# A change to a kernel

A Trainium2 kernel in Tile. Each change is traced through the code before it is run; then its result is given, and at the end why.

## The inputs

The reference program's inputs, by name, type and shape:

~~~text
x: float32 [32, 128, 128]
ctx_1024: float32 [32, 128, 128]
L0_attn_qn_w: float32 [128]
L0_attn_qn_b: float32 [128]
L0_attn_q_w: float32 [128, 128]
L0_attn_q_b: float32 [128]
L0_attn_kvn_w: float32 [128]
L0_attn_kvn_b: float32 [128]
L0_attn_kv_w: float32 [128, 256]
L0_attn_kv_b: float32 [256]
L0_attn_out_w: float32 [128, 128]
L0_attn_out_b: float32 [128]
L0_attn_ln_w: float32 [8]
L0_attn_ln_b: float32 [8]
L0_attn_rh_w: float32 [128, 1]
L0_attn_rh_b: float32 [1]
L0_xattn_w_kv: float32 [128, 2048]
L0_xattn_w_q: float32 [128, 1024]
L0_xattn_w_out1: float32 [1024, 128]
L0_xattn_w_out2: float32 [128, 128]
L0_xattn_gamma: float32 [128]
L0_ffn_router_weight: float32 [16, 128]
L0_ffn_e_bias: float32 [16]
L0_ffn_gate_w: float32 [16, 64, 128]
L0_ffn_up_w: float32 [16, 64, 128]
L0_ffn_down_w: float32 [16, 128, 64]
L0_ffn_sh_gate_w: float32 [128, 128]
L0_ffn_sh_up_w: float32 [128, 128]
L0_ffn_sh_down_w: float32 [128, 128]
L1_attn_w_qkv: float32 [384, 128]
L1_attn_w_out: float32 [128, 128]
L1_attn_sorf_signs: float32 [16, 4, 3, 64]
L1_attn_sorf_scales: float32 [16, 4, 64]
L1_xattn_w_q: float32 [128, 128]
L1_xattn_b_q: float32 [128]
L1_xattn_w_k: float32 [128, 128]
L1_xattn_b_k: float32 [128]
L1_xattn_w_v: float32 [128, 128]
L1_xattn_b_v: float32 [128]
L1_xattn_w_o: float32 [128, 128]
L1_xattn_b_o: float32 [128]
L1_ffn_gate_w: float32 [16, 128]
L1_ffn_expert_bias: float32 [16]
L1_ffn_w1: float32 [16, 128, 128]
L1_ffn_w2: float32 [16, 128, 128]
L1_ffn_w3: float32 [16, 128, 128]
L1_ffn_sw1: float32 [128, 128]
L1_ffn_sw2: float32 [128, 128]
L1_ffn_sw3: float32 [128, 128]
~~~

## The kernel

This version passes the check below. Parts that the changes do not touch are left out, as marked.

~~~python
from contextlib import ExitStack, contextmanager
import numpy as np
import concourse.bass as bass
import concourse.tile as tile
from concourse import mybir
from concourse._compat import with_exitstack
F32 = mybir.dt.float32
I32 = mybir.dt.int32
AF = mybir.ActivationFunctionType
ALU = mybir.AluOpType
AX = mybir.AxisListType
B, S, D = 32, 128, 128
T = B * S
GB = 4
GT = GB * S
NG = T // GT
NH, HD = 16, 8
XC, XD = 8, 64
E = 16
BIG = 1e30
def _constants():
# ... lines 22 to 42 left out
    scale = np.power(f4(10.0), np.linspace(0.0, mel, 4, dtype=f4) / f4(2595.0)) - f4(1.0)
# ... lines 44 to 145 left out
def _spans(pieces):
    out, at = {}, 0
# ... lines 148 to 158 left out
def general_decoder(ctx: ExitStack, tc: tile.TileContext, ins, spans, out: bass.AP):
    nc = tc.nc
    res = ctx.enter_context(tc.tile_pool(name="res", bufs=1))
    st = ctx.enter_context(tc.tile_pool(name="st", bufs=4))
    psum = ctx.enter_context(tc.tile_pool(name="psum", bufs=1, space=bass.MemoryType.PSUM))
    def sm(shape, name):
        return psum.tile(shape, F32, name=name, tag="sm", bufs=3)
    def sc(shape, name):
        return psum.tile(shape, F32, name=name, tag="sc", bufs=5)
# ... lines 168 to 182 left out
    W0X = load("w0x", nc.sync, "wide")
# ... lines 184 to 186 left out
    W1X = load("w1x", nc.sync)
# ... lines 188 to 194 left out
    def ring(n, shape, name, fill):
        tiles = [res.tile(shape, F32, name=f"{name}{k}") for k in range(n)]
        for t in tiles:
            fill(t)
        turn = [0]
# ... lines 200 to 215 left out
        for _ in range(3):
# ... lines 217 to 224 left out
    def centered(wk, src):
        pc = sm([128, GT], "pc")
        mm(pc, lhsT=K["center"], rhs=src, start=True, stop=True)
        xc = wk.tile([128, GT], F32, name="xc", bufs=2)
        nc.scalar.copy(xc, pc)
        sq = wk.tile([128, GT], F32, name="sq", bufs=2)
        nc.scalar.activation(sq, pc, AF.Square)
        return xc, sq
    def variance(sq, nb, eps, extra=0):
# ... lines 234 to 239 left out
    def layernorm(wk, src, dst):
        xc, sq = centered(wk, src)
        _, ve = variance(sq, GB, 1e-5)
        r = st.tile([128, GB], F32, name="r")
        rsqrt(r, ve)
        pr = spread(r, GB, "pr")
        nc.vector.tensor_tensor(dst, xc, pr, ALU.mult)
# ... lines 247 to 259 left out
    def add_projected(g, w, aT, bias):
        po = sm([128, GT], "proj")
        mm(po, lhsT=w, rhs=aT, start=True, stop=True)
# ... lines 263 to 275 left out
    def grouped(head, per=GB):
        made = {}
# ... lines 278 to 283 left out
    def attention8(wk, head, w_v, bv, scale, finish):
        made, aTs = grouped(head), {}
        quarters = [slice(32 * c, 32 * c + 32) for c in range(4)]
        def shifts(u, _):
            g, b = divmod(u, GB)
            tok = bass.ts(b, S)
            _, q, _, _, kb = made(u)
# ... lines 291 to 300 left out
        def weights(u, mb):
            g, b = divmod(u, GB)
            tok = bass.ts(b, S)
            src, _, qb, k, _ = made(u)
            ps = [sc([128, 4, S], "scores") for _ in quarters]
            for p, rows in zip(ps, quarters):
                mm(p, lhsT=ones[rows, :], rhs=mb[rows], start=True, stop=False)
            for p, rows in zip(ps, quarters):
                mm(p, lhsT=k[rows, tok], rhs=qb[rows, :, tok], start=False, stop=True)
            es = []
            for p in ps:
                es.append(wk.tile([128, 4, S], F32, name="e", bufs=8))
                nc.scalar.activation(es[-1], p, AF.Exp, scale=scale)
            return es, values8(src, w_v, b)
        def average(u, made_):
            g, b = divmod(u, GB)
            es, v = made_
            po = sm([128, NH, HD + 1], "po")
            for h in range(NH):
                mm(po[:, h, :], lhsT=es[h // 4][:, h % 4, :], rhs=v[:, h, :], start=True, stop=True)
            rec = st.tile([128, NH], F32, name="rec16")
# ... lines 322 to 332 left out
    def l0_attn():
        wk = phase("l0a")
        scale = 1.0 / float(np.sqrt(HD))
# ... lines 336 to 353 left out
        def head(g):
            xc, sq = centered(wk, x[g])
# ... lines 356 to 360 left out
            rad = st.tile([128, GB], F32, name="rad")
# ... lines 362 to 364 left out
            rad2 = st.tile([128, GB], F32, name="rad2")
# ... lines 366 to 376 left out
            heads = []
            for n, name in ((0, "q"), (2, "k")):
# ... lines 379 to 389 left out
                pc = sm([128, GT], "pc8")
# ... lines 391 to 393 left out
                ysq = wk.tile([128, GT], F32, name="sq", bufs=2)
# ... lines 395 to 435 left out
    def l0_xattn():
        wk = phase("l0x")
        scale = float(XD**-0.5)
        HB = 2
        HT = HB * S
        o2m = st.tile([128, 1], F32, name="o2m")
        nc.vector.tensor_reduce(o2m, W0X["o2"], AX.X, ALU.add)
        nc.vector.tensor_scalar(o2m, o2m, -1.0 / 128, None, ALU.mult)
        o2c = wk.tile([128, 128], F32, name="o2c", bufs=1)
        nc.vector.tensor_scalar(o2c, W0X["o2"], o2m, None, ALU.add)
        normed = {}
        def head(u):
            g, half = divmod(u, GB // HB)
            if half == 0:
                normed[g] = wk.tile([128, GT], F32, name="h", bufs=2)
# ... lines 451 to 471 left out
        made, aTs = grouped(head, HB), {}
# ... lines 473 to 490 left out
        def weights(u, mb):
            tok = bass.ts(u % HB, S)
            qT, kT = made(u)
            es = []
            for n in range(2):
                ps = [sc([128, 4, S], f"scores{r}") for r in range(2)]
                for p, rows in zip(ps, halves):
                    mm(p, lhsT=ones[rows, :], rhs=mb[rows, bass.ts(n, 4), :], start=True, stop=False)
                for c in range(4):
                    for p, rows in zip(ps, halves):
                        cc = 4 * n + c
                        mm(p[:, c, :], lhsT=kT[rows, cc, tok], rhs=qT[rows, cc, tok], start=False, stop=(c == 3))
                for p in ps:
                    es.append(wk.tile([128, 4, S], F32, name="e", bufs=8))
                    nc.scalar.activation(es[-1], p, AF.Exp, scale=scale)
            v = v65()
            for n in range(2):
                ps = sm([128, XC, XD], "pval")
                mm(
                    ps,
                    lhsT=cx[u // GB][:, bass.ts(u % GB, S)],
                    rhs=W0X["v"][:, bass.ts(n, 512)],
                    start=True,
                    stop=True,
                )
                (nc.scalar.copy if n else nc.vector.tensor_copy)(v[:, bass.ts(n, XC), 0:XD], ps)
            return es, v
        def average(u, made_):
            es, v = made_
            a = wk.tile([128, XC, 2, XD], F32, name="ax", bufs=2)
            for n in range(2):
                for r in range(2):
                    po = sm([128, 4, XD + 1], "po")
# ... lines 524 to 531 left out
                    rec = st.tile([128, 4], F32, name="rec4")
# ... lines 533 to 536 left out
            if u % HB == 0:
                aTs[u // HB] = wk.tile([128, XC, HT], F32, name="aT", bufs=1)
# ... lines 539 to 548 left out
        def finish(w, aT):
            g, half = divmod(w, GB // HB)
            cols = bass.ts(half, HT)
            po = sm([128, HT], "po1")
            for c in range(XC):
                mm(
                    po,
                    lhsT=W0X["o1"][:, bass.ts(c, 128)],
                    rhs=aT[:, c, :],
                    start=(c == 0),
                    stop=(c == XC - 1),
                )
            o1 = wk.tile([128, HT], F32, name="o1", bufs=2)
            nc.scalar.activation(o1, po, AF.Relu)
            pc = sm([128, HT], "po2")
            mm(pc, lhsT=o2c, rhs=o1, start=True, stop=True)
            yc = wk.tile([128, HT], F32, name="yc2", bufs=2)
            nc.scalar.copy(yc, pc)
            ysq = wk.tile([128, HT], F32, name="ysq2", bufs=2)
            nc.scalar.activation(ysq, pc, AF.Square)
            _, ve = variance(ysq, HB, 1e-5)
            r = st.tile([128, HB], F32, name="r2")
            rsqrt(r, ve)
            pr = spread(r, HB, "pr2")
            nc.vector.scalar_tensor_tensor(yc, yc, P["gamma"], pr, ALU.mult, ALU.mult)
            nc.vector.tensor_tensor(x[g][:, cols], x[g][:, cols], yc, ALU.add)
# ... lines 575 to 580 left out
        for _ in range(k):
# ... lines 582 to 596 left out
        for d, at in ((1, 0), (2, 3), (3, 5)):
# ... lines 598 to 633 left out
    def mixture(tag, W, route, per, last):
        wk = phase(tag)
# ... lines 636 to 639 left out
        hs = [wk.tile([128, GT], F32, name=f"hx{g}", bufs=1) for g in range(NG)]
# ... lines 641 to 656 left out
        def experts(g, comb):
# ... lines 658 to 660 left out
            cT = wk.tile([E, GT], F32, name="cT", bufs=2)
# ... lines 662 to 672 left out
                sg = wk.tile([128, GT], F32, name="sg", bufs=3)
# ... lines 674 to 690 left out
    def l1_attn():
        wk = phase("l1a")
# ... lines 693 to 731 left out
        def body(g, made):
# ... lines 733 to 740 left out
            for b in range(GB):
# ... lines 742 to 753 left out
                po = sm([128, NH, HD + 1], "po")
# ... lines 755 to 764 left out
            po = sm([128, GT], "proj")
# ... lines 766 to 768 left out
    def l1_xattn():
        wk = phase("l1x")
        scale = 1.0 / float(np.sqrt(HD))
        def head(g):
            h = wk.tile([128, GT], F32, name="h", bufs=2)
            layernorm(wk, x[g], h)
            heads = []
            for name, src in (("q", h), ("k", cx[g])):
                ps = sm([128, GT], "pqk")
                mm(ps, lhsT=W1X[name], rhs=src, start=True, stop=True)
                plain = wk.tile([128, GT], F32, name=name, bufs=2)
                nc.scalar.activation(plain, ps, AF.Identity, bias=P["b_" + name])
                by4 = wk.tile([128, 4, GT], F32, name=name + "b", bufs=2)
                for j in range(4):
                    eng = nc.vector if j % 2 else nc.gpsimd
                    eng.tensor_scalar(by4[:, j, :], plain, K["h_in_4"][:, j : j + 1], None, ALU.mult)
                heads += [plain, by4]
            return cx[g], *heads
        attention8(
            wk, head, W1X["v"], P["b_v"], scale, lambda g, aT: add_projected(g, W1X["o"], aT, P["b_o"])
        )
    phases, late = [], {}
    def phase(name):
        return phases[-1].enter_context(tc.tile_pool(name=name, bufs=2, reuse_waits="tile"))
# ... lines 793 to 807 left out
def fast_decoder(ctx: ExitStack, tc: tile.TileContext, ins, spans, out: bass.AP):
    nc = tc.nc
    res = ctx.enter_context(tc.tile_pool(name="res", bufs=1))
    st = ctx.enter_context(tc.tile_pool(name="st", bufs=4))
# ... lines 812 to 814 left out
    sm, sc, sums, quad = (of_psum(tag) for tag in ("sm", "sc", "sums", "quad"))
# ... lines 816 to 839 left out
    F = load("fast", nc.scalar)
    def load_wide(eng, *names):
        t = res.tile([128, sum(ins[n].shape[1] for n in names)], F32, name="wide")
        at, out = 0, []
# ... lines 844 to 848 left out
    (W0X, load_w0x), (W0F, load_w0f) = load_wide(nc.sync, "w0x", "w0f")
# ... lines 850 to 853 left out
    W1X = load("w1x", nc.sync)
# ... lines 855 to 869 left out
    def ring(pool, n, shape, name, fill):
        tiles = [pool.tile(shape, F32, name=f"{name}{k}", bufs=1) for k in range(n)]
        for t in tiles:
            fill(t)
        turn = [0]
# ... lines 875 to 888 left out
    def rsqrt(dst, src):
        n = src.shape[1]
        t = st.tile([128, n], F32, name=f"newton{n}", bufs=2)
        nc.vector.tensor_scalar(t.bitcast(I32), src.bitcast(I32), 1, None, ALU.logical_shift_right)
        nc.vector.tensor_scalar(dst.bitcast(I32), t.bitcast(I32), -1.0, float(0x5F3759DF), ALU.mult, ALU.add)
        for _ in range(3):
# ... lines 895 to 897 left out
    def power(src, add, exponent, name):
        t = st.tile(list(src.shape), F32, name=name)
        nc.gpsimd.tensor_scalar(t, src, add, None, ALU.add)
        nc.gpsimd.tensor_tensor(t, t, halves[exponent].to_broadcast(list(src.shape)), ALU.pow)
        return t
    def moments(src):
        n = src.shape[1]
        parts = st.tile([128, n, 6], F32, name=f"parts{n}")
        mv = st.tile([128, n, 2], F32, name=f"mv{n}")
        for b in range(n):
            nc.vector.bn_stats(parts[:, b, :], src[:, b, :])
            nc.vector.bn_aggr(mv[:, b, :], parts[:, b, :])
        return mv
    def normed(wk, g, mv, r):
        n = wk.tile([128, GB, D], F32, name="xn", bufs=2)
        for b in range(GB):
            eng = nc.gpsimd if b % 2 else nc.vector
            eng.tensor_scalar(n[:, b, :], x[g][:, b, :], mv[:, b, 0:1], r[:, b : b + 1], ALU.subtract, ALU.mult)
        return n
    def by_feature(n, dst, plus=None):
        pt = sm([128, GB, S], "pxn")
        for b in range(GB):
            nc.tensor.transpose(pt[:, b, :], n[:, b, :], ident)
        pt = pt.rearrange("p b s -> p (b s)")
        if plus is None:
# ... lines 923 to 931 stand in the diff
        ap = ap.unsqueeze(at)
        shape = list(ap.shape)
        shape[at] = n
# ... lines 935 to 938 left out
    def by_token(lhs, w, n=GB):
        po = sm([128, n, D], "proj")
        for b in range(n):
            mm(po[:, b, :], lhsT=lhs[:, bass.ts(b, S)], rhs=w, start=True, stop=True)
        return po
    def add_projected(g, w, aT):
        nc.vector.tensor_tensor(x[g], x[g], by_token(aT, w), ALU.add)
# ... lines 946 to 951 left out
    def steps(*stages):
        for s in range(max(at + every * n for _, at, every, n in stages)):
            for stage, at, every, n in stages:
                k, rest = divmod(s - at, every)
                if rest == 0 and 0 <= k < n:
                    stage(k)
    NU = NG * GB
    quarters = [slice(32 * c, 32 * c + 32) for c in range(4)]
    def attention8(wk, scale, made, w, checked=True):
        aTs, recs, es = {}, {}, {}
        AT_BUFS = 2 if checked else 1
        spread = with_ones(wk, 3)
        def weights(u):
            g, b = divmod(u, GB)
            tok = bass.ts(b, S)
            v, qb, k = made[g]
            v = spread(v[:, b])
            with in_a_row():
                ps = quad([128, 4, 4, S], "scores")
                for c, rows in enumerate(quarters):
                    mm(ps[:, c], lhsT=k[rows, tok], rhs=qb[rows, :, tok], start=True, stop=True)
            e = []
            es[u] = e, v
            for n in range(2):
                e.append(wk.tile([128, 8, S], F32, name="e", bufs=E_BUFS))
                nc.scalar.activation(e[-1], ps[:, bass.ts(n, 2)].rearrange("p c i s -> p (c i) s"), AF.Exp, scale=scale)
        def average(u):
            g, b = divmod(u, GB)
            e, v = es.pop(u)
            po = sm([128, 4, S], "sums")
# ... lines 982 to 984 left out
            if b == 0:
                aTs[g] = wk.tile([128, GT], F32, name="aT", bufs=AT_BUFS)
                recs[g] = wk.tile([128, GB, 4, 4], F32, name="rec16", bufs=2)
            tt = wk.tile([128, 4, 4, 32], F32, name="by_token", bufs=1)
            nc.vector.transpose(tt.rearrange("p i t r -> p (i t r)"), po.rearrange("p i s -> p (i s)"))
            rec = recs[g][:, b]
# ... lines 991 to 996 left out
            if checked and b == GB - 1:
                in_range(wk, recs.pop(g).rearrange("p b i t -> p (b i t)"))
        return weights, average, lambda g: add_projected(g, w, aTs.pop(g))
    def in_range(wk, rec):
        n = rec.shape[1]
        t = wk.tile([128, n], F32, name="in_range", bufs=1)
        nc.gpsimd.tensor_scalar(t, rec, 1e-25, 1e20, ALU.max, ALU.min)
        nc.gpsimd.tensor_tensor(t, t, rec, ALU.subtract)
        nc.gpsimd.tensor_tensor(off[:, 0:n], off[:, 0:n], t, ALU.add)
    def folded_bias(w, bv, b, name):
        p = sm([128, D], name)
        mm(p, lhsT=bv.to_broadcast([128, 128]), rhs=w, start=True, stop=True)
        t = res.tile([128, D], F32, name=name)
# ... lines 1010 to 1013 left out
    def l0_attn(wk):
        scale = 1.0 / float(np.sqrt(HD))
        NQ = 3 * D + 1
        raw = F["qkvr"]
        wf = wk.tile([128, NQ], F32, name="qk", bufs=12)
        nc.vector.tensor_scalar(wf[:, 0:D], raw[:, 0:D], P["qn_w"], None, ALU.mult)
        nc.vector.tensor_scalar(wf[:, D : 3 * D], raw[:, D : 3 * D], P["kvn_w"], None, ALU.mult)
        nc.vector.tensor_copy(wf[:, 3 * D :], raw[:, 3 * D :])
        pw = sm([128, NQ], "pw")
        mm(pw, lhsT=K["center"], rhs=wf, start=True, stop=False)
        mm(pw[:, 0:D], lhsT=P["qn_b"].to_broadcast([128, 128]), rhs=raw[:, 0:D], start=False, stop=False)
        mm(pw[:, D : 3 * D], lhsT=P["kvn_b"].to_broadcast([128, 128]), rhs=raw[:, D : 3 * D], start=False, stop=True)
        wc = wk.tile([128, NQ], F32, name="wc", bufs=1)
        nc.vector.tensor_tensor(wc, pw, F["qkvr_b"], ALU.add)
        share = wk.tile([128, 1], F32, name="share", bufs=1)
        nc.vector.memset(share, 1.0 / 128)
# ... lines 1030 to 1034 left out
        nc.vector.scalar_tensor_tensor(most[:, 0:1], P["ln_w"], 16.0 * scale / NH, P["ln_w"], ALU.mult, ALU.mult)
        nc.vector.scalar_tensor_tensor(most[:, 1:2], P["ln_b"], 2.0 * scale / NH, P["ln_b"], ALU.mult, ALU.mult)
        pm = sm([128, 2], "pmost")
        mm(pm, lhsT=ones, rhs=most, start=True, stop=True)
# ... lines 1039 to 1045 stand in the diff
            v2 = st.tile([128, GB], F32, name="v2")
            nc.gpsimd.tensor_tensor(v2, mv[:, :, 1], r1, ALU.mult)
            nc.gpsimd.tensor_tensor(v2, v2, r1, ALU.mult)
# ... lines 1049 to 1060 stand in the diff
            for b in range(GB):
                ps = sm([128, NQ], "qkvr")
                mm(ps, lhsT=h[:, bass.ts(b, S)], rhs=wc, start=True, stop=True)
                pairs = ps[:, 0 : 2 * D].rearrange("p (n h d) -> p n h d", n=2, d=2)
                t = wk.tile([128, 2, D // 2, 2], F32, name="rotsin", bufs=2)
                nc.vector.tensor_tensor(t, swapped(pairs), sin, ALU.mult)
                yb = y[:, b].rearrange("p n (h d) -> p n h d", d=2)
                nc.vector.tensor_tensor(yb, pairs, cos, ALU.mult)
# ... lines 1069 to 1090 stand in the diff
            rsqrt(f2.rearrange("p b h -> p (b h)"), f.rearrange("p b h -> p (b h)"))
# ... lines 1092 to 1098 stand in the diff
                for b in range(GB):
                    nc.tensor.transpose(pt[:, b, :], y[:, b, n, :], ident)
                turned.append(pt.rearrange("p b s -> p (b s)"))
            k = wk.tile([128, GT], F32, name="k", bufs=1)
            nc.vector.tensor_scalar(k, turned[1], P["ln_w"], P["ln_b"], ALU.mult, ALU.add)
            qb = wk.tile([128, 4, GT], F32, name="qb", bufs=1)
            for j in range(4):
                nc.scalar.activation(
# ... lines 1107 to 1121 stand in the diff
        def project(name, w):
            g, half = divmod(w, GB // HB)
            src = hs[g] if name == "q" else cx[g]
            made[name, w] = []
            for c in range(0, XC, 2):
                ps = sm([128, 2, HT], "pqk")
                for d in range(2):
                    mm(
                        ps[:, d, :],
                        lhsT=W0X[name][:, bass.ts(c + d, 128)],
                        rhs=src[:, bass.ts(half, HT)],
# ... lines 1133 to 1135 left out
                t = wk.tile([128, 2, HT], F32, name="qk", bufs=12)
# ... lines 1137 to 1140 left out
                made[name, w].append(t)
        def weights(u):
            w, b = divmod(u, HB)
            tok = bass.ts(b, S)
            e = []
            with in_a_row():
                ps = quad([128, 2, 2, 4, S], "xscores")
                for n in range(2):
                    for c in range(4):
                        for r, rows in enumerate(halves):
                            q, k = (made[i, w][2 * n + c // 2][rows, c % 2, tok] for i in "qk")
                            mm(ps[:, n, r, c, :], lhsT=k, rhs=q, start=True, stop=True)
# ... lines 1153 to 1159 stand in the diff
                    pv,
                    lhsT=cx[u // GB][:, bass.ts(u % GB, S)],
                    rhs=W0X["v"][:, bass.ts(n, 512)],
                    start=True,
                    stop=True,
                )
                nc.vector.tensor_copy(v[:, bass.ts(n, XC), :], pv)
            es[u] = e, v
        def average(u):
# ... lines 1169 to 1176 stand in the diff
                    mm(
                        ps[rows, :],
                        lhsT=ones_by_4[:, i, :],
# ... lines 1180 to 1183 left out
            nc.vector.reciprocal(recs[w][:, b], ps)
            for n in range(2):
                po = sm([128, 4, S], "po")
                for c in range(4):
                    for r, rows in enumerate(halves):
                        mm(
                            po[rows, c, :],
# ... lines 1191 to 1195 left out
                nc.scalar.copy(avs[w][n][:, :, bass.ts(b, S)], po)
        def normalize(w):
            rec = recs.pop(w).rearrange("p b s -> p (b s)")
            in_range(wk, rec)
            with in_a_row():
                ps = quad([128, 4, 2, HT], "wide_rec")
                for n in range(2):
                    for j, rows in enumerate(quarters):
# ... lines 1204 to 1212 stand in the diff
                    po,
                    lhsT=W0X["o1"][:, bass.ts(c, 128)],
                    rhs=aT[c // 4][:, c % 4, :],
# ... lines 1216 to 1265 stand in the diff
        m = v.shape[1]
        eq = st.tile([128, m, n], F32, name=f"eq{n}", bufs=2)
        top = st.tile([128, m], F32, name=f"top{n}", bufs=2)
        for _ in range(k):
            nc.vector.tensor_reduce(top, v, AX.X, ALU.max)
            nc.vector.tensor_tensor(eq, v, rep(top, n, 2), ALU.is_equal)
            nc.vector.tensor_tensor(eq, eq, rep(desc, m, 1), ALU.mult)
            nc.vector.tensor_reduce(top, eq, AX.X, ALU.max)
# ... lines 1274 to 1277 left out
    def route_groups(lg, wk):
        s = wk.tile([128, NBR, E], F32, name="s", bufs=1)
        nc.scalar.activation(s, lg, AF.Sigmoid)
        v = wk.tile([128, NBR, E], F32, name="v", bufs=1)
# ... lines 1282 to 1284 left out
        for d, at in ((1, 0), (2, 3), (3, 5)):
            w = 4 - d
            nc.vector.tensor_tensor(pairs[:, :, at : at + w], v4[:, :, 0:w], v4[:, :, d:4], ALU.add)
        gs = wk.tile([128, NBR, 4], F32, name="gs", bufs=1)
        nc.vector.tensor_reduce(gs.rearrange("p b q -> p (b q)"), pairs, AX.X, ALU.max)
# ... lines 1290 to 1292 left out
        pick(v, E, 4, K["desc16"])
        picked(v)
        nc.vector.tensor_tensor(v, v, s, ALU.mult)
        den = st.tile([128, NBR], F32, name="den")
        nc.vector.tensor_reduce(den, v, AX.X, ALU.add)
        nc.vector.tensor_scalar(den, den, 1e-20, None, ALU.add)
        nc.vector.reciprocal(den, den)
        comb = wk.tile([128, NBR, E], F32, name="comb", bufs=1)
        nc.vector.scalar_tensor_tensor(comb, v, 2.5, rep(den, E, 2), ALU.mult, ALU.mult)
        return comb
    def route_softmax(lg, wk):
        s = wk.tile([128, NBR, E], F32, name="s", bufs=1)
        nc.vector.tensor_copy(s, lg)
        v = wk.tile([128, NBR, E], F32, name="v", bufs=1)
        nc.vector.tensor_tensor(v, s, rep(P["expert_bias"], NBR, 1), ALU.add)
        pick(v, E, 4, K["desc16"])
# ... lines 1309 to 1311 left out
        top = st.tile([128, NBR], F32, name="rtop")
        nc.vector.tensor_reduce(top, v, AX.X, ALU.max)
        nc.vector.tensor_tensor(v, v, rep(top, E, 2), ALU.subtract)
        nc.scalar.activation(v, v, AF.Exp)
        den = st.tile([128, NBR], F32, name="den")
        nc.vector.tensor_reduce(den, v, AX.X, ALU.add)
        nc.vector.reciprocal(den, den)
        comb = wk.tile([128, NBR, E], F32, name="comb", bufs=1)
        nc.vector.tensor_tensor(comb, v, rep(den, E, 2), ALU.mult)
        return comb
    def mixture(tag, W, route, per, last):
        nch = E // per
        NS = 4
        dram = ctx.enter_context(tc.tile_pool(name=tag + "d", bufs=4, space=bass.MemoryType.DRAM))
# ... lines 1326 to 1332 stand in the diff
            by_feature(xn.pop(g), hs[g])
        def routing(wk, n):
            lg = sm([128, NBR, E], "logits")
            for i, g in enumerate(groups(n)):
# ... lines 1337 to 1349 stand in the diff
        def fetch(wk, g):
            cd = weights.pop(g)
            shares[g] = []
            for c in range(0, nch, NS):
                t = wk.tile([128, NS, GT], F32, name="share", bufs=16 // NS)
# ... lines 1355 to 1359 left out
        ys = {}
        def experts(wk, u):
            g, half = divmod(u, 2)
            if half == 0:
                ys[g] = sums([128, GT], "y")
            y, h = ys[g], hs[g]
            for c in range(nch // 2) if half == 0 else range(nch // 2, nch + 1):
# ... lines 1367 to 1374 left out
                sg = wk.tile([128, GT], F32, name="sg", bufs=4)
# ... lines 1376 to 1380 left out
            if half == 0:
# ... lines 1382 to 1388 left out
                return
            nc.scalar.copy(t, y)
            pt = sm([128, GB, D], "pyt")
# ... lines 1392 to 1401 stand in the diff
        NR = NG // R
        def groups(stage):
            return lambda n: [stage(g) for g in range(n * R, (n + 1) * R)]
        steps(
# ... lines 1406 to 1420 stand in the diff
        qkv_at = W1A.spans["q"][0]
        NF = 32
        had = K["hadamard"][0:64, :]
# ... lines 1424 to 1442 left out
        cos, sin = (rep(F[n].rearrange("p (h d) -> p h d", d=2), 2, 1) for n in ("cos1t", "sin1t"))
        v64 = [wk.tile([128, 4, 64], F32, name=f"v64_{n}", bufs=1) for n in range(3 * GB)]
        for t in v64:
# ... lines 1446 to 1452 stand in the diff
        def project(g):
            h = hs.pop(g)
            rot = wk.tile([128, GB, 2 * D], F32, name="rot", bufs=1)
            vs = []
            for b in range(GB):
                ps = sm([128, 3 * D], "qkv")
                mm(ps, lhsT=h[:, bass.ts(b, S)], rhs=W1A.tile[:, qkv_at : qkv_at + 3 * D], start=True, stop=True)
                pairs = ps[:, 0 : 2 * D].rearrange("p (n h d) -> p n h d", n=2, d=2)
                t = wk.tile([128, 2, D // 2, 2], F32, name="rotsin", bufs=2)
# ... lines 1462 to 1465 left out
                vs.append(v64[(g * GB + b) % (3 * GB)])
                nc.scalar.copy(vs[-1][:, :, 0:32], ps[:, 2 * D :].rearrange("p (c d) -> p c d", c=4))
            rots[g] = rot, vs
        def turn(g):
            rot, vs = rots.pop(g)
            turned[g] = [vs]
            for n in range(2):
                pt = sm([128, GB, S], "prot")
                for b in range(GB):
                    nc.tensor.transpose(pt[:, b, :], rot[:, b, bass.ts(n, D)], ident)
                y = wk.tile([128, GB, S], F32, name=f"y{n}", bufs=1)
                nc.scalar.copy(y, pt)
                y2 = wk.tile([128, GB, S], F32, name=f"y2{n}", bufs=1)
                nc.gpsimd.tensor_tensor(y2, y, y, ALU.mult)
                turned[g] += [y, y2]
        def features_q(g):
            _, q, q2, _, _ = turned[g]
# ... lines 1483 to 1492 left out
        def features_k(g):
            vs, _, _, k, k2 = turned.pop(g)
# ... lines 1495 to 1504 left out
            phis[g] = phis[g], kphi, vs
        sbs = {}
        def totals(u):
            g, b = divmod(u, GB)
            _, kphi, vs = phis[g]
            pS = sm([128, 4, 64], "pS")
            for c in range(4):
                mm(pS[:, c, :], lhsT=kphi[b // 2][:, c, b % 2, :], rhs=vs[b][:, c, :], start=True, stop=True)
            sbs[u] = late[0].tile([128, 4, 64], F32, name="sb", bufs=3)
            heads = lambda t: t.rearrange("p c (n h d) -> p (c n) h d", n=2, d=HD)
            nc.vector.tensor_tensor(heads(sbs[u]), heads(pS), rep(rep(K["q_of_32"], 8, 1), HD, 3), ALU.mult)
        def average(u):
            g, b = divmod(u, GB)
            qphi, sb = phis[g][0], sbs.pop(u)
            if b == 0:
                aTs[g] = late[0].tile([128, GT], F32, name="aT", bufs=2)
            po = sm([128, 2, S], "fsums")
            for n in range(2):
                for c, rows in enumerate(quarters):
                    mm(
                        po[rows, n, :],
# ... lines 1526 to 1529 left out
                    )
            rec = late[0].tile([128, S], F32, name="frec", bufs=2)
            nc.vector.reciprocal(rec, po[:, 1])
# ... lines 1533 to 1539 stand in the diff
        nc.vector.tensor_scalar(bq4, K["h_in_4"], P["b_q"], None, ALU.mult)
# ... lines 1541 to 1547 stand in the diff
            for b in range(GB):
                mm(pv[:, b], lhsT=cx[g][:, bass.ts(b, S)], rhs=W1X["v"], start=True, stop=True)
            vs = wk.tile([128, GB, D], F32, name="vs", bufs=2)
            nc.vector.tensor_copy(vs, pv)
            ps = sm([128, GT], "pk")
            mm(ps, lhsT=W1X["k"], rhs=cx[g], start=True, stop=True)
            k = wk.tile([128, GT], F32, name="k", bufs=1)
            nc.scalar.activation(k, ps, AF.Identity, bias=P["b_k"])
            made[g] = vs, None, k
        def turn(g):
            hs[g] = wk.tile([128, GT], F32, name="hq", bufs=1)
            by_feature(xn.pop(g), hs[g])
        def project(g):
            ps = sm([128, GT], "pq")
            mm(ps, lhsT=W1X["q"], rhs=hs.pop(g), start=True, stop=True)
            qb = wk.tile([128, 4, GT], F32, name="qb", bufs=1)
            for j in range(4):
                nc.scalar.activation(
                    qb[:, j, :], ps, AF.Identity, bias=bq4[:, j : j + 1], scale=K["h_in_4"][:, j : j + 1]
# ... lines 1567 to 1582 stand in the diff
            (lambda g: turn(g + 1), 7, 4, NG - 1),
            (xturn, 11, 4, NG),
            (xweights, 12, 1, NU),
            (totals, 5, 1, NU),
            (features_k, 4, 4, NG),
# ... lines 1588 to 1595 stand in the diff
        zero = wk.tile([128, 2 * S], F32, name="zero", bufs=1)
        nc.vector.tensor_scalar(zero, off, 0.0, None, ALU.is_equal)
        low = edge.tile([128, 1], F32, name="low")
        nc.vector.tensor_reduce(low, zero, AX.X, ALU.min)
# ... lines 1600 to 1602 left out
        nc.vector.tensor_reduce(lowest, pt, AX.X, ALU.min)
# ... lines 1604 to 1608 left out
    E_BUFS = 5
    def phase(name, banks=plain_psum):
# ... lines 1611 to 1613 left out
        psums.append(
            phases[-1].enter_context(tc.tile_pool(name=name + "p", bufs=1, space=space, reuse_waits="tile"))
        )
        return phases[-1].enter_context(tc.tile_pool(name=name, bufs=2, reuse_waits="tile"))
# ... lines 1618 to 1627 left out
    with tc.tile_pool(name="l1early", bufs=1, reuse_waits="tile") as early:
        late = []
        with scope():
            stages = []
            def l1_setup(_, k):
                stages.extend(l1_attn(early, late))
# ... lines 1634 to 1640 stand in the diff
        mixture1 = mixture("l1f", W1F, route_softmax, 1, True)
        with scope():
            second_layers(stages, early, late, mixture1)
    with scope():
        mixture_layer("l1f", mixture1, ((lambda wk, _: not_ok(wk), 9, 1, 1),))
    bad = nc.values_load(
        flag[0:1, 0:1], min_val=0, max_val=1, skip_runtime_bounds_check_because="a comparison made it"
# ... lines 1648 to 1653 left out
def kernel(**inputs):
# ... lines 1655 to 1657 left out
    arrays = {
        n: np.ascontiguousarray(np.concatenate([np.asarray(v) for v in p.values()], 1)) for n, p in pieces.items()
    }
    spans = {n: _spans(p) for n, p in pieces.items()}
    arrays["x"] = np.ascontiguousarray(np.asarray(inputs["x"]).reshape(T, D).T)
    arrays["ctx"] = np.ascontiguousarray(np.asarray(inputs["ctx_1024"]).reshape(T, D).T)
# ... lines 1664 to 1668 left out
    out = nc.dram_tensor("out_0_dram", (D, T), F32, kind="ExternalOutput").ap()
# ... lines 1670 to 1672 left out
    return np.ascontiguousarray(r.results[0]["out_0_dram"].T).reshape(B, S, D)
~~~

## The check

Each version is built for the chip and then run in the instruction-level simulator with its race detector on. The run must end, and the outputs must be finite and agree with the reference within bounds. A version can fail by a data race, a semaphore race, a deadlock, NaN or inf, wrong values, a read of memory that it has not written, or a refusal by the build. The simulator fills memory that was never written with NaN and refuses most reads of bytes that still belong to an earlier tile. Tile gives a tile its slot at its first write; tiles of one tag take their slots in the order in which the code first writes them, while other ready work may be reordered; a deadlock over slots is found when the kernel is built. The race detector takes semaphore waits and drains, with what follows from them, as order. Queue order serves between TensorE's matmuls and transposes, except in the row-tile case below; on another engine it does not order a compute instruction's write after an earlier compute instruction's read, whatever the distance. It also counts as data races, when nothing orders them, two engines on one PSUM bank and 32-partition quadrant, reads included; two matmuls from different row tiles of one tiling mode into one bank and quadrant; and two Pool instructions in which different Q7 cores both read or both write the same 16 partitions, the cores being counted from each operand's start partition. A wait on an engine's compute instruction covers its earlier compute instructions. Most reads of SBUF or PSUM bytes last written under another tensor's name are refused, padding included.

## Change 1, to the kernel above

~~~diff
--- before.py
+++ after.py
@@ -923,9 +923,9 @@
             nc.scalar.copy(dst, pt)
         else:
             nc.scalar.activation(dst, pt, AF.Identity, bias=plus)
-    def layernorm(wk, g):
+    def norm_factors(g):
         mv = moments(x[g])
-        return normed(wk, g, mv, power(mv[:, :, 1], 1e-5, -0.5, "r"))
+        return mv, power(mv[:, :, 1], 1e-5, -0.5, "r")
     def four(ap):
         return ap.rearrange("p (b s) -> p b s", b=GB)
     def rep(ap, n, at):
@@ -1039,7 +1039,7 @@
         nc.vector.tensor_reduce(most[:, 0:1], pm, AX.X, ALU.add)
         nc.vector.tensor_scalar(off[:, 0:1], most[:, 0:1], -50.0, 0.0, ALU.add, ALU.max)
         cos, sin = (rep(F[n].rearrange("p (h d) -> p h d", d=2), 2, 1) for n in ("cos0t", "sin0t"))
-        xn, backs, ys, made = {}, {}, {}, {}
+        factors, xn, hs, backs, ys, made = {}, {}, {}, {}, {}, {}
         def norms(g):
             mv = moments(x[g])
             r1 = power(mv[:, :, 1], 1e-5, -0.5, "r1")
@@ -1049,12 +1049,15 @@
             r2 = power(v2, 1e-5, -0.5, "r2")
             backs[g] = power(v2, 1e-5, 0.5, "back")
             nc.gpsimd.tensor_tensor(r2, r2, r1, ALU.mult)
-            xn[g] = normed(wk, g, mv, r2)
+            factors[g] = mv, r2
+        def scaled(g):
+            xn[g] = normed(wk, g, *factors.pop(g))
             add_bias(g, F["out_b"])
+        def turn_in(g):
+            hs[g] = wk.tile([128, GT], F32, name="h", bufs=2)
+            by_feature(xn.pop(g), hs[g], share)
         def project(g):
-            h = wk.tile([128, GT], F32, name="h", bufs=2)
-            by_feature(xn.pop(g), h, share)
-            back = backs.pop(g)
+            h, back = hs.pop(g), backs.pop(g)
             y = wk.tile([128, GB, 2, D], F32, name="y", bufs=1)
             rad = st.tile([128, GB], F32, name="rad")
             vs = wk.tile([128, GB, D], F32, name="vs", bufs=2)
@@ -1069,22 +1072,28 @@
                 nc.gpsimd.tensor_tensor(yb, yb, t, ALU.add)
                 nc.vector.tensor_tensor(rad[:, b : b + 1], ps[:, 3 * D :], back[:, b : b + 1], ALU.mult)
                 nc.scalar.copy(vs[:, b], ps[:, 2 * D : 3 * D])
+            ys[g] = y, rad, vs
+        def head_means(g):
+            y, rad, _ = ys[g]
             nc.vector.tensor_scalar(rad, rad, P["rh_b"], 0.01, ALU.add, ALU.mult)
             nc.vector.tensor_scalar(rad, rad, 0.5, 2.0, ALU.max, ALU.min)
-            rad2 = st.tile([128, GB], F32, name="rad2")
-            nc.vector.scalar_tensor_tensor(rad2, rad, 1.0 / HD, rad, ALU.mult, ALU.mult)
-            ys[g] = y, rad, rad2, vs
-        def head_norms(g):
-            y, rad, rad2, _ = ys[g]
             heads = y.rearrange("p b n (h d) -> p (b n h) d", d=HD)
             m = st.tile([128, GB * 2 * NH], F32, name="m8", bufs=2)
             nc.vector.tensor_reduce(m, heads, AX.X, ALU.add)
             nc.vector.tensor_scalar(m, m, 1.0 / HD, None, ALU.mult)
             nc.gpsimd.tensor_tensor(heads, heads, rep(m, HD, 2), ALU.subtract)
-            sq = wk.tile([128, GB * 2 * NH, HD], F32, name="e", bufs=E_BUFS)
-            nc.scalar.activation(sq, heads, AF.Square)
+        sqs = {}
+        def head_squares(g):
+            heads = ys[g][0].rearrange("p b n (h d) -> p (b n h) d", d=HD)
+            sqs[g] = wk.tile([128, GB * 2 * NH, HD], F32, name="e", bufs=E_BUFS)
+            nc.scalar.activation(sqs[g], heads, AF.Square)
+        def head_norms(g):
+            y, rad, _ = ys[g]
+            heads = y.rearrange("p b n (h d) -> p (b n h) d", d=HD)
+            rad2 = st.tile([128, GB], F32, name="rad2")
+            nc.vector.scalar_tensor_tensor(rad2, rad, 1.0 / HD, rad, ALU.mult, ALU.mult)
             f = st.tile([128, GB, 2 * NH], F32, name="f8", bufs=2)
-            nc.vector.tensor_reduce(f.rearrange("p b h -> p (b h)"), sq, AX.X, ALU.add)
+            nc.vector.tensor_reduce(f.rearrange("p b h -> p (b h)"), sqs.pop(g), AX.X, ALU.add)
             nc.vector.tensor_tensor(f, f, rep(rad2, 2 * NH, 2), ALU.mult)
             nc.vector.tensor_scalar(f, f, 1e-5, None, ALU.add)
             f2 = st.tile([128, GB, 2 * NH], F32, name="f82", bufs=2)
@@ -1092,7 +1101,7 @@
             nc.vector.tensor_tensor(f2, f2, rep(rad, 2 * NH, 2), ALU.mult)
             nc.vector.tensor_tensor(heads, heads, rep(f2.rearrange("p b h -> p (b h)"), HD, 2), ALU.mult)
         def turn(g):
-            y, _, _, vs = ys.pop(g)
+            y, _, vs = ys.pop(g)
             turned = []
             for n in range(2):
                 pt = sm([128, GB, S], "pturn")
@@ -1107,15 +1116,18 @@
                     qb[:, j, :], turned[0], AF.Identity, bias=lnb4[:, j : j + 1], scale=lnw4[:, j : j + 1]
                 )
             made[g] = vs, qb, k
-        return norms, project, head_norms, turn, *attention8(wk, scale, made, F["o0"], False)
+        stages = norms, scaled, turn_in, project, head_means, head_squares, head_norms, turn
+        return *stages, *attention8(wk, scale, made, F["o0"], False)
     def l0_xattn(wk):
         scale = float(XD**-0.5)
         HB = 2
         HT = HB * S
         halves = [slice(64 * r, 64 * r + 64) for r in range(2)]
-        xn, hs, made, es, avs, recs, sums_of = {}, {}, {}, {}, {}, {}, {}
+        factors, xn, hs, made, es, avs, recs, sums_of = {}, {}, {}, {}, {}, {}, {}, {}
         def norm(g):
-            xn[g] = layernorm(wk, g)
+            factors[g] = norm_factors(g)
+        def scaled(g):
+            xn[g] = normed(wk, g, *factors.pop(g))
         def turn(g):
             hs[g] = wk.tile([128, GT], F32, name="h", bufs=2)
             by_feature(xn.pop(g), hs[g])
@@ -1153,7 +1165,7 @@
             for n in range(2):
                 e.append(wk.tile([128, 8, S], F32, name="e", bufs=E_BUFS))
                 nc.scalar.activation(e[-1], ps[:, n].rearrange("p r c s -> p (r c) s"), AF.Exp, scale=scale)
-            v = wk.tile([128, 2 * XC, XD], F32, name="v", bufs=2)
+            v = wk.tile([128, 2 * XC, XD], F32, name="v", bufs=1)
             for n in range(2):
                 pv = sm([128, XC, XD], "pval")
                 mm(
@@ -1169,8 +1181,8 @@
             e, v = es.pop(u)
             w, b = divmod(u, HB)
             if b == 0:
-                avs[w] = [wk.tile([128, 4, HT], F32, name="av", bufs=3) for _ in range(2)]
-                recs[w] = wk.tile([128, HB, S], F32, name="rec", bufs=3)
+                avs[w] = [wk.tile([128, 4, HT], F32, name="av", bufs=4) for _ in range(2)]
+                recs[w] = wk.tile([128, HB, S], F32, name="rec", bufs=2)
             ps = sm([128, S], "xsums")
             for i in range(4):
                 for j, rows in enumerate(quarters):
@@ -1204,9 +1216,9 @@
                         mm(ps[:, j, n, :], lhsT=F["widen"][rows, bass.ts(n, 128)], rhs=rec[rows, :], start=True, stop=True)
             for n in range(2):
                 nc.vector.tensor_tensor(avs[w][n], avs[w][n], ps[:, :, n, :], ALU.mult)
-        def finish(w):
+        o1s, outs = {}, {}
+        def finish_a(w):
             aT = avs.pop(w)
-            g, half = divmod(w, GB // HB)
             po = sm([128, HT], "po1")
             for c in range(XC):
                 mm(
@@ -1216,50 +1228,66 @@
                     start=(c == 0),
                     stop=(c == XC - 1),
                 )
-            o1 = wk.tile([128, HT], F32, name="o1", bufs=1)
-            nc.scalar.activation(o1, po, AF.Relu)
-            pc = by_token(o1, W0X["o2"], HB)
+            o1s[w] = wk.tile([128, HT], F32, name="o1", bufs=1)
+            nc.scalar.activation(o1s[w], po, AF.Relu)
+        def finish_b(w):
+            pc = by_token(o1s.pop(w), W0X["o2"], HB)
             mv = moments(pc)
-            r = power(mv[:, :, 1], 1e-5, -0.5, "r2x")
+            y = wk.tile([128, HB, D], F32, name="yc2", bufs=1)
+            for b in range(HB):
+                nc.vector.scalar_tensor_tensor(y[:, b], pc[:, b, :], mv[:, b, 0:1], F["gamma"], ALU.subtract, ALU.mult)
+            outs[w] = y, power(mv[:, :, 1], 1e-5, -0.5, "r2x")
+        def finish_c(w):
+            g, half = divmod(w, GB // HB)
+            y, r = outs.pop(w)
             for b in range(HB):
                 xb = x[g][:, half * HB + b, :]
-                t = wk.tile([128, D], F32, name="yc2", bufs=1)
-                nc.vector.scalar_tensor_tensor(
-                    t, pc[:, b, :], mv[:, b, 0:1], F["gamma"], ALU.subtract, ALU.mult
-                )
-                nc.vector.scalar_tensor_tensor(xb, t, r[:, b : b + 1], xb, ALU.mult, ALU.add)
-        return norm, turn, project, weights, average, normalize, finish
+                nc.vector.scalar_tensor_tensor(xb, y[:, b], r[:, b : b + 1], xb, ALU.mult, ALU.add)
+        return norm, scaled, turn, project, weights, average, normalize, finish_a, finish_b, finish_c
     def ahead(wk, stages, at):
-        norm, turn, routing, send, _, _ = stages
+        norm, scaled, turn, routing, send, _, _ = stages
         R = NBR // GB
         return (
+            (lambda g: turn(wk, g), at + 2, 1, R),
+            (lambda g: scaled(wk, g), at + 1, 1, R),
             (lambda g: norm(wk, g), at, 1, R),
-            (lambda g: turn(wk, g), at + 1, 1, R),
-            (lambda n: routing(wk, n), at + R + 1, 1, 1),
-            (lambda n: send(wk, n), at + R + 4, 1, 1),
+            (lambda n: routing(wk, n), at + R + 2, 1, 1),
+            (lambda n: send(wk, n, "xn"), at + R + 5, 1, 1),
         )
     def first_layers(after):
         wk = phase("l0", attention_psum)
-        norms, project, head_norms, turn, weights, average, finish = l0_attn(wk)
-        xnorm, xturn, xproject, xweights, xaverage, xnormalize, xfinish = l0_xattn(wk)
+        (
+            norms, scaled, turn_in, project, head_means, head_squares, head_norms, turn, weights, average, finish,
+        ) = l0_attn(wk)
+        (
+            xnorm, xscaled, xturn, xproject, xweights, xaverage, xnormalize, xfinish_a, xfinish_b, xfinish_c,
+        ) = l0_xattn(wk)
         NW = NU // 2
         steps(
-            (xweights, 11, 1, NU),
+            (xfinish_a, 15, 2, NW),
+            (xturn, 11, 4, NG),
+            (xweights, 12, 1, NU),
             (average, 6, 1, NU),
+            (scaled, 1, 4, NG),
+            (xnorm, 10, 4, NG),
+            (head_squares, 3, 4, NG),
+            (lambda w: xproject("q", w), 11, 2, NW),
+            (lambda w: xproject("k", w), 10, 2, NW),
+            (project, 2, 4, NG),
+            (lambda k: weights(2 * k), 5, 2, NU // 2),
+            (xnormalize, 14, 2, NW),
+            (xfinish_b, 15, 2, NW),
             (finish, 9, 4, NG),
-            (xnorm, 9, 4, NG),
-            (project, 1, 4, NG),
-            (xnormalize, 13, 2, NW),
-            (weights, 5, 1, NU),
-            (lambda w: xproject("k", w), 9, 2, NW),
-            (lambda w: xproject("q", w), 10, 2, NW),
             (norms, 0, 4, NG),
-            (head_norms, 2, 4, NG),
-            (xfinish, 13, 2, NW),
-            (xaverage, 11, 1, NU),
+            (head_norms, 3, 4, NG),
+            (xaverage, 12, 1, NU),
+            (lambda k: weights(2 * k + 1), 6, 2, NU // 2),
             (turn, 4, 4, NG),
-            (xturn, 9, 4, NG),
-            *ahead(wk, after, 30),
+            (turn_in, 1, 4, NG),
+            (xscaled, 10, 4, NG),
+            (head_means, 2, 4, NG),
+            (xfinish_c, 15, 2, NW),
+            *ahead(wk, after, 31),
         )
     NBR = 8
     def pick(v, n, k, desc):
@@ -1326,7 +1354,9 @@
         groups = lambda n: range(n * NBR // GB, (n + 1) * NBR // GB)
         xn, hs, combs, weights, shares = {}, {}, {}, {}, {}
         def norm(wk, g):
-            xn[g] = layernorm(wk, g)
+            xn[g] = norm_factors(g)
+        def scaled(wk, g):
+            xn[g] = normed(wk, g, *xn[g])
         def turn(wk, g):
             pool = edge if g in groups(0) else wk
             hs[g] = pool.tile([128, GT], F32, name="hx", bufs=2 if g in groups(0) else 5)
@@ -1337,13 +1367,13 @@
                 for b in range(GB):
                     mm(lg[:, i * GB + b, :], lhsT=hs[g][:, bass.ts(b, S)], rhs=W["r"], start=True, stop=True)
             combs[n] = route(lg, edge)
-        def send(wk, n):
+        def send(wk, n, tag="cT"):
             comb = combs.pop(n)
             for i, g in enumerate(groups(n)):
                 pt = sm([E, GB, S], "pct")
                 for b in range(GB):
                     nc.tensor.transpose(pt[:, b, :], comb[:, i * GB + b, :], ident)
-                cT = wk.tile([E, GT], F32, name="xn", bufs=2)
+                cT = wk.tile([E, GT], F32, name=tag, bufs=2)
                 nc.scalar.copy(cT, pt.rearrange("p b s -> p (b s)"))
                 weights[g] = dram.tile([E, GT], F32, name="combined")
                 nc.sync.dma_start(out=weights[g], in_=cT)
@@ -1392,10 +1422,10 @@
             for b in range(GB):
                 nc.tensor.transpose(pt[:, b, :], t[:, bass.ts(b, S)], ident)
             nc.vector.tensor_tensor(x[g], x[g], pt, ALU.add)
-        return norm, turn, routing, send, fetch, experts
+        return norm, scaled, turn, routing, send, fetch, experts
     def mixture_layer(tag, stages, more=()):
         wk = phase(tag, mixture_psum)
-        norm, turn, routing, send, fetch, experts = (
+        norm, scaled, turn, routing, send, fetch, experts = (
             lambda k, stage=stage: stage(wk, k) for stage in stages
         )
         R = NBR // GB
@@ -1406,15 +1436,17 @@
             (fetch, 0, 1, 1),
             (lambda _: fetch(1), 0, 1, 1),
             (lambda _: groups(norm)(1), 0, 1, 1),
+            (lambda _: groups(scaled)(1), 0, 1, 1),
             (lambda _: groups(turn)(1), 0, 1, 1),
-            (lambda n: groups(norm)(n + 2), 3, 4, NR - 2),
+            (lambda n: groups(norm)(n + 2), 2, 4, NR - 2),
             (lambda n: routing(n + 1), 0, 4, NR - 1),
-            (lambda n: groups(turn)(n + 2), 3, 4, NR - 2),
+            (lambda n: groups(scaled)(n + 2), 3, 4, NR - 2),
             (lambda n: send(n + 1), 3, 4, NR - 1),
             (lambda n: fetch(2 * n + 2), 3, 4, NR - 1),
             (lambda n: fetch(2 * n + 3), 4, 4, NR - 1),
             *((lambda k, more=stage: more(wk, k), *when) for stage, *when in more),
             (experts, 0, 1, 2 * NG),
+            (lambda n: groups(turn)(n + 2), 3, 4, NR - 2),
         )
     def l1_attn(early, late):
         wk = early
@@ -1446,7 +1478,9 @@
             nc.gpsimd.memset(t[:, :, 32:], 1.0)
         xn, hs, rots, turned, phis, aTs = {}, {}, {}, {}, {}, {}
         def norm(g):
-            xn[g] = layernorm(wk, g)
+            xn[g] = norm_factors(g)
+        def scaled(g):
+            xn[g] = normed(wk, g, *xn[g])
         def turn_in(g):
             hs[g] = wk.tile([128, GT], F32, name="h", bufs=1)
             by_feature(xn.pop(g), hs[g])
@@ -1533,7 +1567,7 @@
             nc.vector.scalar_tensor_tensor(aTs[g][:, bass.ts(b, S)], rec, 1e6, po[:, 0], ALU.min, ALU.mult)
         def finish(g):
             add_projected(g, W1A["o"], aTs.pop(g))
-        return norm, turn_in, project, turn, features_q, features_k, totals, average, finish
+        return norm, scaled, turn_in, project, turn, features_q, features_k, totals, average, finish
     def l1_xattn(early, wk):
         scale = 1.0 / float(np.sqrt(HD))
         bq4 = wk.tile([128, 4], F32, name="bq4", bufs=1)
@@ -1541,7 +1575,9 @@
         bias = folded_bias(W1X["o"], P["b_v"], F["b_o"], "bias1x")
         xn, made, hs = {}, {}, {}
         def norm(g):
-            xn[g] = layernorm(early, g)
+            xn[g] = norm_factors(g)
+        def scaled(g):
+            xn[g] = normed(early, g, *xn[g])
             add_bias(g, bias)
         def values(g):
             pv = sm([128, GB, D], "pval")
@@ -1567,16 +1603,16 @@
                 )
             vs, _, k = made[g]
             made[g] = vs, qb, k
-        return norm, values, turn, project, *attention8(wk, scale, made, W1X["o"])
+        return norm, scaled, values, turn, project, *attention8(wk, scale, made, W1X["o"])
     def second_layers(stages, early, late, after):
         wk = phase("l1", attention_psum)
         late.append(wk)
-        norm, turn_in, project, turn, features_q, features_k, totals, average, finish = stages
-        xnorm, xvalues, xturn, xproject, xweights, xaverage, xfinish = l1_xattn(early, wk)
+        norm, scaled, turn_in, project, turn, features_q, features_k, totals, average, finish = stages
+        xnorm, xscaled, xvalues, xturn, xproject, xweights, xaverage, xfinish = l1_xattn(early, wk)
         steps(
             (xaverage, 13, 1, NU),
             (average, 6, 1, NU),
-            (lambda g: norm(g + 1), 4, 4, NG - 1),
+            (lambda g: scaled(g + 1), 4, 4, NG - 1),
             (features_q, 4, 4, NG),
             (lambda g: turn_in(g + 1), 5, 4, NG - 1),
             (xnorm, 10, 4, NG),
@@ -1588,8 +1624,10 @@
             (xfinish, 16, 4, NG),
             (lambda g: project(g + 1), 5, 4, NG - 1),
             (finish, 9, 4, NG),
+            (xscaled, 10, 4, NG),
             (xvalues, 10, 4, NG),
             (xproject, 11, 4, NG),
+            (lambda g: norm(g + 1), 3, 4, NG - 1),
             *ahead(early, after, 30),
         )
     def not_ok(wk):
@@ -1634,7 +1672,7 @@
             mixture_layer(
                 "l0f",
                 mixture0,
-                ((l1_setup, 10, 1, 1), *((lambda _, k, i=i: stages[i](k), 11 + i, 1, 1) for i in range(4))),
+                ((l1_setup, 10, 1, 1), *((lambda _, k, i=i: stages[i](k), 11 + i, 1, 1) for i in range(5))),
             )
         ((W1F, load_w1f),) = load_wide(nc.sync, "w1f")
         load_w1f()
~~~

### Trace

1. Inventory, in diff order.
- `layernorm` becomes `norm_factors` (stats only); `normed` is called later.
- l0_attn: `norms` splits into `norms`/`scaled`/`turn_in`; `rad2` moves to `head_norms`; `head_means` and `head_squares` split off (tags "xn", "h", "y", "e", st tags).
- l0_xattn: `norm`/`scaled`; "v" bufs 2→1, "av" 3→4, "rec" 3→2; `finish` becomes a/b/c, and "yc2" grows to [128,2,128].
- `ahead`: adds `scaled`; send uses tag "xn".
- `first_layers`: new stage table.
- mixture: `scaled`, send tag "cT" by default, `turn` placed after `experts`.
- l1_attn, l1_xattn, `second_layers`, and five pre-run stages in l0f.

2. Names. `normed(wk, g, mv, r)` receives `*factors.pop(g)` = (mv, r2) in l0_attn and (mv, r) in l0_xattn, or `*xn[g]` = (mv, r): two values each, matching. l0_attn returns 8+3 = 11 and 11 are unpacked; l0_xattn 10 and 10; mixture 7 and 7 (`ahead` also 7); l1_attn 10 and 10; l1_xattn 4+3+1 = 8? Its list is norm, scaled, values, turn, project = 5, plus 3 = 8, and the unpacking xnorm, xscaled, xvalues, xturn, xproject, xweights, xaverage, xfinish is 8. Every printed fast-path caller of `layernorm` is converted.

3. l0 data order. For group g: norms at 4g, scaled 4g+1 (5th in the list), turn_in 4g+1 (20th), project 4g+2 (10th), head_means 4g+2 (22nd), head_squares 4g+3 (7th), head_norms 4g+3 (16th), turn 4g+4. The two weights entries give u=2k at 5+2k and u=2k+1 at 6+2k, so weights(u) runs at 5+u. average(u) is at 6+u, and finish(g) at 4g+9 follows average(4g+3) in that step. Each read has its writer earlier. `add_bias` still follows `normed`'s read of x[g], so the numbers are unchanged.

4. "k" and "qb" have one slot. Could turn(g+1) at 4g+8 write before weights(4g+3) at 4g+8 reads? That u is odd, so it comes from the `weights(2 * k + 1)` entry, which stands immediately before `(turn, 4, 4, NG)`. At step 8, weights(3) precedes turn(1). The slot is released by earlier code. "y" lives 4g+2 to 4g+4, next written at 4g+6; "vs" (2 slots) lives 4g+2 to 4g+8, third use at 4g+10.

5. "e" has `E_BUFS = 5`. Take step 15, an odd step with all users: weights(9)'s 2 tiles are live from step 14; xweights(3) makes 4; average(9) frees 2; head_squares(3) makes 3; weights(10) makes 5; head_norms frees 1 and xaverage(3) frees 2. The peak is exactly 5. Read as a strict rotation, weights(10) reuses the two tiles that average(9) just released, and on step 16 xweights(4) reuses xweights(3)'s tiles. Neither reading needs later code.

6. x side. xturn(g) is at 4g+11 (2nd), project q(w) at 11+2w (8th), k(w) at 10+2w, xweights(u) at 12+u. "qk" with 12 slots: at step 12, k0+q0 = 8 tiles, then k1 makes 12; at step 13 xweights(1) runs before q(1) and frees 8. "v" with one slot: xweights(u) and xaverage(u) share step 12+u, in that order, before v(u+1). "av": w's pair is made at 12+2w and last read in xfinish_a at 15+2w; the next pair comes at 14+2w, giving 4 of 4. "rec": xnormalize(w) at 14+2w is 12th and rec(w+1) is written by the 17th stage, so 2 suffice.

7. finish a/b/c share step 15+2w at positions 1, 13, 23: "o1" and "yc2" with one slot each are written and read inside the step. `avs.pop(w)` follows xnormalize(w) of the previous step. In finish_b, `pc` is the sole PSUM input of `scalar_tensor_tensor`, with gamma in SBUF. This agrees with the Trainium skill's page on PSUM, which allows VectorE one PSUM tensor input. finish_c reads only SBUF; r is produced on Pool from SBUF `mv`.

8. "h" and "xn" in l0. h from turn_in spans step 4g+1 to 4g+2; xturn's h spans 4g+11 to q(2g+1) at 4g+13, 8th, before turn_in (20th). "xn": x's tile spans 4g+10 to 4g+11, l0's stays inside 4g+1. ahead(31): norm 31, 32; scaled 32, 33; turn 33, 34; routing 35; send 38. x[0] and x[1] are final at 17 and 21.

9. Does send at 38 deadlock on "xn"? xscaled(7) is also at 38 and holds one of 2 slots until xturn(7) at 39; send writes two cT tiles. The first takes the free slot and is released by its `dma_start`; slots come from a free pool, so the second can take that one. Were rotation strict, the second would wait on xturn(7), whose transposes and copy do not depend on send; the depth of "sm" there is left out. No cycle is shown.

10. Mixture. scaled(n+2) at 3+4n writes two "xn" tiles that stay live until turn, now after experts in that step. send(n+1) falls between them; with tag "xn" it would block for ever, but `tag="cT"` gives it its own slots. norm(n+2) at 2+4n reads x[4..7] before experts alters them (step 8 on). "hx": at step 3 tiles 2,3,4,5; at step 7 tiles 4,5,6,7; within 5. routing(2) at 4 follows turn at 3.

11. Second layers. norm(g+1) at 4g+3, scaled 4g+4, turn_in 4g+5; group 0's five stages run at 11 to 15 in l0f, x[0] being final after experts(1). xnorm is at 4g+10 after finish at 4g+9; xscaled same step, xturn 4g+11. "xn" in early: spans 4g+4..4g+5 and 4g+10..4g+11, with ahead(30) scaled 31, 32, turn 32, 33, send 37. Two slots hold. st's "mv4" and "r" keep at most 3 of 4 live.

12. Space. l0: v −4096, av +4096, rec −1024, yc2 +512 = −512 bytes. Mixture: cT adds 2×2048 = 4096 bytes; the pool's other tags are partly left out, so the total cannot be formed.

13. Forecast. No printed line yields a fault. The riskiest accesses are the exact fits, "k"/"qb" at one slot and "e" at five; the `weights(2 * k + 1)` entry standing before `turn`, and `average` standing before the even weights, close them. The remaining risk is unseen space for cT or a slot cycle through unseen PSUM depths. A pass is expected.

Verdict before the run: it passes the check (chance of passing: 83 in 100).

### Result

The version passed the check.

## Why change 1 passed

A near version deadlocked:

~~~text
DeadlockException: Deadlock detected!
Tile wide_7345 (needed by I-7346, InstDMACopy from kernel.py::847) is waiting for a slot of tag 'wide' (without tag= or offset=, a tile's tag is its name) of pool 'res' (bufs=1); all of that tag's slots are held by wide_91.
Tile xn_6356 (needed by I-6357, InstTensorCopy from kernel.py::1377) is waiting for a slot of tag 'xn' (without tag= or offset=, a tile's tag is its name) of pool 'l0f' (bufs=2); all of that tag's slots are held by xn_6341, xn_6346.
Tile pyt_6421 (needed by I-6422, InstMatmult from kernel.py::1423) is waiting for a slot of tag 'sm' of pool 'l0fp' (bufs=2); all of that tag's slots are held by pct_6351, pct_6360.
[cut]
~~~

From that version to this one:

~~~diff
--- before.py
+++ after.py
@@ -1253,5 +1253,5 @@
             (lambda g: norm(wk, g), at, 1, R),
             (lambda n: routing(wk, n), at + R + 2, 1, 1),
-            (lambda n: send(wk, n), at + R + 5, 1, 1),
+            (lambda n: send(wk, n, "xn"), at + R + 5, 1, 1),
         )
     def first_layers(after):
@@ -1368,5 +1368,5 @@
                     mm(lg[:, i * GB + b, :], lhsT=hs[g][:, bass.ts(b, S)], rhs=W["r"], start=True, stop=True)
             combs[n] = route(lg, edge)
-        def send(wk, n):
+        def send(wk, n, tag="cT"):
             comb = combs.pop(n)
             for i, g in enumerate(groups(n)):
@@ -1374,5 +1374,5 @@
                 for b in range(GB):
                     nc.tensor.transpose(pt[:, b, :], comb[:, i * GB + b, :], ident)
-                cT = wk.tile([E, GT], F32, name="xn", bufs=2)
+                cT = wk.tile([E, GT], F32, name=tag, bufs=2)
                 nc.scalar.copy(cT, pt.rearrange("p b s -> p (b s)"))
                 weights[g] = dram.tile([E, GT], F32, name="combined")
~~~

The easiest place to break is the mixture's step 3. `scaled` fills both slots of "xn" (`bufs=2`) with groups 4 and 5. They are freed only by `turn`, which now stands after `experts`. `send(n + 1)` runs between them.

In the near version `send` also named its tile "xn". The message shows the ring. `xn_6356`, needed by an `InstTensorCopy` (likely `nc.scalar.copy(cT, ...)`), waits on `xn_6341` and `xn_6346`, likely the two normed tiles. The copies that would free `pct_6351` and `pct_6360` cannot finish, so both "sm" slots stay held and `pyt_6421` of `experts` waits. `turn`'s "pxn" tile is also an `sm` tile and comes later in the code. By the rule that tiles of one tag are first written in code order, it cannot pass `pyt`, so "xn" is never released. The wait of `wide_7345` is likely downstream.

`cT = wk.tile([E, GT], F32, name=tag, bufs=2)` with default "cT" cuts the ring: the copies no longer need "xn". `ahead` keeps "xn": its own turns come before its send, and at the send in `first_layers` (step 38) only the tile of `xscaled(7)` still holds a slot until `xturn(7)` at step 39, so one of the two is left.

On a chip. No chip run of this version is shown, and a pass in the simulator leaves that open.

The trace in hindsight. The forecast was right. Step 10 decided it: it saw two "xn" tiles live across `send`, said the old tag "would block for ever", and named `tag="cT"`. It did not spell out the "sm" half of the ring, which the message supplies.

Step 10 also has one false detail: "before experts alters them (step 8 on)". Trip 8 is half 0 and returns before the printed write to `x[g]`, so the first such write to x[4] is at step 9; the conclusion stands. Step 1 misplaces one split: the diff cuts `turn_in` out of `project`, not out of `norms`. The later steps do not rest on that.

Step 13 ranks "k", "qb" and "e" as riskiest, though the near run points at "xn".

Steps 9, 12 and 13 left doubts on left-out lines: the late send in `first_layers`, the space for "cT" and the PSUM depths. The pass settles all three.

To carry over. When a stage that frees a tag's slots is moved later in a step table, check every tile of that tag first written in between, and whether the freeing stage itself needs a PSUM slot queued behind the blocked one.
